# A change to a kernel

A Trainium2 kernel in raw Bass. Each change is traced through the code before it is run; then its result is given, and at the end why.

## The inputs

From the reference program:

~~~python
kernel_name = 'mk_conv_seq_d1_conv_nchw256_4e88a3'
~~~

The reference program's inputs, by name, type and shape:

~~~text
x: float32 [32, 256, 80, 80]
L0_conv_w1: float32 [128, 256]
L0_conv_bn1_g: float32 [128]
L0_conv_bn1_b: float32 [128]
L0_conv_bn1_m: float32 [128]
L0_conv_bn1_v: float32 [128]
L0_conv_router_w: float32 [4, 128]
L0_conv_router_b: float32 [4]
L0_conv_ew: float32 [4, 128, 128, 3, 3]
L0_conv_ebn_g: float32 [4, 128]
L0_conv_ebn_b: float32 [4, 128]
L0_conv_ebn_m: float32 [4, 128]
L0_conv_ebn_v: float32 [4, 128]
L0_conv_w3: float32 [256, 128]
L0_conv_bn3_g: float32 [256]
L0_conv_bn3_b: float32 [256]
L0_conv_bn3_m: float32 [256]
L0_conv_bn3_v: float32 [256]
~~~

## The kernel

This version passes the check below.

~~~python
from contextlib import ExitStack
from math import lcm
import concourse.bass as bass
from concourse import mybir
P = 128
F32 = mybir.dt.float32
F32R = mybir.dt.float32r
BF16 = mybir.dt.bfloat16
ACT = mybir.ActivationFunctionType
ALU = mybir.AluOpType
AX_X = mybir.AxisListType.X
BN_EPS = 0.001
CHUNK = 512
BLOCK = 32
QUARTERS = 4
HALF = CHUNK // 2
BLOCKS = HALF // BLOCK
PIECE = 640
PERIOD = 10
RING = PERIOD * CHUNK // PIECE
TOK_SLOTS = 5
HEAD = 4
LEAD = 6
LAG = 3
LATE_WEIGHTS_AT = -2
EARLY_PIECES = 3
TINY = 1.1754943508222875e-38
MIX_STEPS = 7
MIX_MUL = [1, 2, 4, 6]
MIX_ADD = [None, 3, 5, 7]
MIX_NEEDS = [None, 2, 4, 6]
GATE_TURNS = [["turned_logits", "diff", "beats", "rank", "top", "second_logit"],
              ["second", "gap", "weight", "rest", "low", "turned_gates"]]
GATE_OPS = GATE_TURNS[0] + GATE_TURNS[1]
GATE_AT = {name: n + 1 for n, name in enumerate(GATE_OPS)}
SIDE_TURNS = [["part_sum", "logits"], ["signed_tanh", "half_more"]]
SIDE_OPS = SIDE_TURNS[0] + SIDE_TURNS[1]
SIDE_AT = {name: n + 1 for n, name in enumerate(SIDE_OPS)}
PAIRS = PERIOD // 2
def moe_conv_kernel(
    nc: bass.Bass,
    x: bass.AP,
    w1: bass.AP,
    bn1_g: bass.AP,
    bn1_b: bass.AP,
    bn1_m: bass.AP,
    bn1_v: bass.AP,
    router_w: bass.AP,
    router_b: bass.AP,
    ew: bass.AP,
    ebn_g: bass.AP,
    ebn_b: bass.AP,
    ebn_m: bass.AP,
    ebn_v: bass.AP,
    w3: bass.AP,
    bn3_g: bass.AP,
    bn3_b: bass.AP,
    bn3_m: bass.AP,
    bn3_v: bass.AP,
    out: bass.AP,
):
    B, C1, H, W = x.shape
    C = w1.shape[0]
    C2 = w3.shape[0]
    E = router_w.shape[0]
    HW = H * W
    TAPS = ew.shape[3] * ew.shape[4]
    CENTER = TAPS // 2
    KC = C1 // P
    CO = C2 // P
    PARTS = 3
    NBN = 1 + E + CO
    n_chunks = B * HW // CHUNK
    n_pieces = B * HW // PIECE
    pieces_per_image = HW // PIECE
    sp_pieces = lcm(RING, pieces_per_image)
    sp_images = sp_pieces // pieces_per_image
    assert C == P and C1 == KC * P and C2 == CO * P and KC == 2 and CO == 2 and E == 4
    assert HW % PIECE == 0 and B * HW % CHUNK == 0 and n_chunks % PERIOD == 0 and n_chunks >= 2 * PERIOD
    assert n_pieces % sp_pieces == 0 and PIECE * RING == CHUNK * PERIOD
    x_v = x.rearrange("b (k p) h w -> b p k (h w)", p=P)
    out_v = out.rearrange("b (k p) h w -> b p k (h w)", p=P)
    ew_v = ew.rearrange("e o c h w -> o e (c h w)")
    w3_v = w3.rearrange("(j p) c -> p j c", p=P)
    ctx = ExitStack()
    with ctx:
        def sb(name, shape, dt=F32):
            return ctx.enter_context(nc.sbuf_tensor(name, shape, dt))
        def sem(name):
            return ctx.enter_context(nc.semaphore(name))
        x_ring = sb("x_ring", [P, KC, RING * PIECE])
        out_ring = sb("out_ring", [P, CO, RING * PIECE])
        x_hi = sb("x_hi", [P, 2, KC, CHUNK], F32R)
        x_lo = sb("x_lo", [P, 2, KC, CHUNK], F32R)
        tok_hi = sb("tok_hi", [P, TOK_SLOTS, CHUNK], F32R)
        tok_lo = sb("tok_lo", [P, TOK_SLOTS, CHUNK], F32R)
        y = sb("y", [P, E, CHUNK])
        acc = sb("acc", [P, E - 1, CHUNK])
        mix_hi = sb("mix_hi", [P, 2, CHUNK], F32R)
        mix_lo = sb("mix_lo", [P, 2, CHUNK], F32R)
        w1_raw = sb("w1_raw", [P, C1])
        w3_raw = sb("w3_raw", [P, CO, C])
        ew_raw = sb("ew_raw", [P, E, C * TAPS])
        rw_raw = sb("rw_raw", [E, C])
        w_scaled = sb("w_scaled", [P, KC + E + CO, P])
        wT_hi = sb("wT_hi", [P, KC + E + CO, P], F32R)
        wT_lo = sb("wT_lo", [P, KC + E + CO, P], F32R)
        router_both = sb("router_both", [P, QUARTERS * (P + BLOCK)], F32R)
        router_hi = sb("router_hi", [P, QUARTERS * (P + BLOCK)], F32R)
        bn_g = sb("bn_g", [P, NBN])
        bn_b = sb("bn_b", [P, NBN])
        bn_m = sb("bn_m", [P, NBN])
        bn_v = sb("bn_v", [P, NBN])
        bn_root = sb("bn_root", [P, NBN])
        bn_r = sb("bn_r", [P, NBN])
        bn_t = sb("bn_t", [P, NBN])
        bn_scale = sb("bn_scale", [P, NBN])
        shift = sb("shift", [P, NBN])
        rb = sb("rb", [P, E])
        tie = sb("tie", [P, E, E])
        turned_logits = sb("turned_logits", [P, BLOCKS, BLOCK])
        G8 = [P, BLOCKS, E]
        part_sum = sb("part_sum", G8)
        logits = sb("logits", G8)
        top = sb("top", [P, BLOCKS])
        second_logit = sb("second_logit", G8)
        gap = sb("gap", [P, BLOCKS])
        tanh_gap = sb("tanh_gap", [P, BLOCKS])
        half_sign = sb("half_sign", G8)
        half_more = sb("half_more", G8)
        half = sb("half", [P, 1])
        signed_tanh = sb("signed_tanh", G8)
        gate_parts = sb("gate_parts", [P, BLOCKS, BLOCK], BF16)
        gates_T = sb("gates_T", [P, PAIRS, HALF], BF16)
        select = sb("select", [P, QUARTERS * E, P], BF16)
        ident = sb("ident", [P, P])
        ps_tok = ctx.enter_context(nc.psum_tensor("ps_tok", [P, CHUNK], F32))
        ps_y = ctx.enter_context(nc.psum_tensor("ps_y", [P, 2, CHUNK], F32))
        ps_gate = ctx.enter_context(nc.psum_tensor("ps_gate", [P, 2, CHUNK], F32))
        ps_out = ctx.enter_context(nc.psum_tensor("ps_out", [P, CHUNK], F32))
        ps_logits = ctx.enter_context(nc.psum_tensor("ps_logits", [P, CHUNK], F32))
        ps_gating = ctx.enter_context(nc.psum_tensor("ps_gating", [P, CHUNK], F32))
        GW = BLOCKS * E
        logits_copy, rank, weight, rest = (
            ps_gating[:, k * GW:(k + 1) * GW].rearrange("p (b e) -> p b e", e=E) for k in range(4))
        diff, beats = (
            ps_gating[:, k * GW:(k + E) * GW].rearrange("p (b e f) -> p b e f", e=E, f=E) for k in (4, 4 + E))
        second = ps_gating[:, (4 + 2 * E) * GW:(4 + 2 * E) * GW + BLOCKS]
        both_hi = router_both[:, :].rearrange("p (q c) -> p q c", q=QUARTERS)[:, :, 0:E]
        both_lo = router_both[:, :].rearrange("p (q c) -> p q c", q=QUARTERS)[:, :, E:2 * E]
        hi_alone = router_hi[:, :].rearrange("p (q c) -> p q c", q=QUARTERS)[:, :, 0:E]
        parts = gate_parts[:, :, 0:E * PARTS].rearrange("p b (e t) -> p b e t", t=PARTS)
        params_in = sem("params_in")
        late_weights_in = sem("late_weights_in")
        consts_made = sem("consts_made")
        bn_step = sem("bn_step")
        root_made = sem("root_made")
        w_folded = sem("w_folded")
        w_turned = sem("w_turned")
        w_high = sem("w_high")
        w_ready = sem("w_ready")
        x_loaded = [sem(f"x_loaded{n}") for n in range(RING)]
        out_free = [sem(f"out_free{n}") for n in range(RING)]
        x_hi_made = sem("x_hi_made")
        x_lo_made = sem("x_lo_made")
        conv_done = sem("conv_done")
        tok_silu = sem("tok_silu")
        tok_hi_made = sem("tok_hi_made")
        tok_lo_made = sem("tok_lo_made")
        router_done = sem("router_done")
        gate_step = sem("gate_step")
        tanh_made = sem("tanh_made")
        part_made = sem("part_made")
        logits_copied = sem("logits_copied")
        sign_made = sem("sign_made")
        side_step = sem("side_step")
        expert_done = sem("expert_done")
        y_made = sem("y_made")
        gate_spread = sem("gate_spread")
        mix_step = sem("mix_step")
        mix_hi_made = sem("mix_hi_made")
        mix_lo_made = sem("mix_lo_made")
        out_done = [sem(f"out_done{j}") for j in range(CO)]
        out_silu = [sem(f"out_silu{j}") for j in range(CO)]
        res_added = sem("res_added")
        block = ctx.enter_context(nc.Block())
        PARAMS = 3 * 4 + 3
        ROUTER_TURN = KC
        HIGHS_AT = [t + (t > ROUTER_TURN) for t in range(KC + 1 + E + CO)]
        def shifted(i, o, n, by):
            return i, o + by, None if n is None else n + by
        def exists(n):
            return n is None or 0 <= n < n_chunks
        def has_before(n, least):
            return n is None or n >= least
        def count(i, o, each=1, plus=0):
            return i * (each * PERIOD) + (each * o + plus)
        def pairs(i, o, each=1, plus=0):
            return i * (each * PAIRS) + (each * (o // 2) + plus)
        def made(i, o, name):
            return pairs(i, o, len(GATE_OPS), GATE_AT[name])
        def side_made(i, o, name):
            return pairs(i, o, len(SIDE_OPS), SIDE_AT[name])
        def bank(o, e):
            return 1 - o % 2 if e == 2 else o % 2
        def rounds(i, o):
            return i + o // PERIOD
        def pieces_of(o):
            at = o % PERIOD * CHUNK
            return sorted({at // PIECE, (at + CHUNK - 1) // PIECE})
        def place(o):
            at = o % PERIOD * CHUNK
            return slice(at, at + CHUNK)
        def run_steps(engine, step, lead_in):
            for s in range(-LEAD, 0):
                lead_in(0, s, s)
            for s in range(HEAD):
                step(0, s, s)
            with engine.Fori(0, n_chunks // PERIOD - 1) as i:
                for u in range(PERIOD):
                    step(i, HEAD + u, None)
            for s in range(n_chunks - PERIOD + HEAD, n_chunks + LAG):
                step(s // PERIOD, s % PERIOD, s)
        @block.sync
        def _(sp):
            def load(image, k):
                ring = k % RING * PIECE
                off = k % pieces_per_image * PIECE
                sp.dma_start(x_ring[:, :, ring:ring + PIECE], x_v[image, :, :, off:off + PIECE])\
                    .then_inc(x_loaded[k % RING], 16)
            load(0, 0)
            with nc.allow_non_contiguous_dma(reason="batch norm parameters, once"):
                for dst, bn1, ebn, bn3 in ((bn_v, bn1_v, ebn_v, bn3_v), (bn_g, bn1_g, ebn_g, bn3_g),
                                           (bn_b, bn1_b, ebn_b, bn3_b), (bn_m, bn1_m, ebn_m, bn3_m)):
                    sp.dma_start(dst[:, 0:1], bn1.rearrange("(p a) -> p a", a=1)).then_inc(params_in, 16)
                    sp.dma_start(dst[:, 1:1 + E], ebn.rearrange("e p -> p e")).then_inc(params_in, 16)
                    sp.dma_start(dst[:, 1 + E:NBN], bn3.rearrange("(j p) -> p j", p=P)).then_inc(params_in, 16)
            sp.dma_start(rb[:, :], router_b.rearrange("(a e) -> a e", a=1).to_broadcast([P, E])).then_inc(params_in, 16)
            sp.dma_start(w1_raw[:, :], w1).then_inc(params_in, 16)
            sp.dma_start(rw_raw[:, :], router_w).then_inc(params_in, 16)
            for n in range(RING):
                sp.sem_inc(out_free[n], 16)
            def store(image, k):
                ring = k % RING * PIECE
                off = k % pieces_per_image * PIECE
                sp.dma_start(out_v[image, :, :, off:off + PIECE], out_ring[:, :, ring:ring + PIECE])\
                    .then_inc(out_free[k % RING], 16)
            def piece(i, k, more):
                last_chunk = -(-(k + 1) * PIECE // CHUNK) - 1
                sp.wait_ge(res_added, i * (sp_pieces * PIECE // CHUNK) + (last_chunk + 1))
                store(i * sp_images + k // pieces_per_image, k)
                if more:
                    load(i * sp_images + (k + RING) // pieces_per_image, k + RING)
            for k in range(1, RING):
                if k == EARLY_PIECES:
                    sp.dma_start(ew_raw[:, :, :], ew_v).then_inc(late_weights_in, 16)
                    sp.dma_start(w3_raw[:, :, :], w3_v).then_inc(late_weights_in, 16)
                load(0, k)
            sp_loops = n_pieces // sp_pieces
            if sp_loops > 1:
                with sp.Fori(0, sp_loops - 1) as i:
                    for k in range(sp_pieces):
                        piece(i, k, True)
            for k in range(sp_pieces):
                piece(sp_loops - 1, k, k + RING < sp_pieces)
            for n in range(RING):
                sp.wait_ge(out_free[n], 16 * (n_pieces // RING + 1))
        @block.gpsimd
        def _(pool):
            nc.gpsimd.memset(ident[:, :], 0.0).then_inc(consts_made, 1)
            nc.gpsimd.memset(select[:, :, :], 1.0).then_inc(consts_made, 1)
            nc.gpsimd.memset(half[:, :], 0.5).then_inc(consts_made, 1)
            nc.gpsimd.memset(tie[:, :, :], -TINY).then_inc(consts_made, 1)
            nc.gpsimd.memset(gate_parts[:, :, :], 0.0).then_inc(consts_made, 1)
            nc.gpsimd.memset(router_both[:, :].bitcast(F32), 0.0).then_inc(consts_made, 1)
            nc.gpsimd.memset(router_hi[:, :].bitcast(F32), 0.0).then_inc(consts_made, 1)
            pool.wait_ge(consts_made, 7)
            nc.gpsimd.affine_select(out=ident[:, :], in_=ident[:, :], compare_op=ALU.not_equal, fill=1.0, base=0,
                                    pattern=[[-1, P]], channel_multiplier=1).then_inc(consts_made, 1)
            nc.gpsimd.affine_select(out=tie[:, :, :], in_=tie[:, :, :], compare_op=ALU.is_gt, fill=0.0, base=0,
                                    pattern=[[1, E], [-1, E]], channel_multiplier=0).then_inc(consts_made, 1)
            for_parts = select[:, :, :].rearrange("p (q e) m -> p q e m", q=QUARTERS)
            nc.gpsimd.affine_select(out=for_parts, in_=for_parts, compare_op=ALU.is_ge, fill=0.0, base=0,
                                    pattern=[[-BLOCK, QUARTERS], [-PARTS, E], [0, P]], channel_multiplier=1)\
                .then_inc(consts_made, 1)
            pool.wait_ge(consts_made, 10)
            nc.gpsimd.affine_select(out=for_parts, in_=for_parts, compare_op=ALU.is_ge, fill=0.0, base=PARTS - 1,
                                    pattern=[[BLOCK, QUARTERS], [PARTS, E], [0, P]], channel_multiplier=-1)\
                .then_inc(consts_made, 1)
            def side_gate(i, o, n, turn):
                if not exists(n) or turn >= len(SIDE_TURNS[o % 2]):
                    return
                name = SIDE_TURNS[o % 2][turn]
                if name == "part_sum":
                    pool.wait_ge(gate_step, made(i, o, "turned_logits"))
                    nc.gpsimd.tensor_tensor(part_sum[:, :, :], turned_logits[:, :, 0:E],
                                            turned_logits[:, :, E:2 * E], ALU.add).then_inc(side_step, 1)
                elif name == "logits":
                    pool.wait_ge(side_step, side_made(i, o, "part_sum"))
                    nc.gpsimd.tensor_tensor(logits[:, :, :], part_sum[:, :, :],
                                            rb[:, :].unsqueeze(1).broadcast_to(G8), ALU.add).then_inc(side_step, 1)
                elif name == "signed_tanh":
                    pool.wait_ge(sign_made, pairs(i, o, 1, 1))
                    pool.wait_ge(tanh_made, pairs(i, o, 1, 1))
                    nc.gpsimd.tensor_tensor(signed_tanh[:, :, :], half_sign[:, :, :],
                                            tanh_gap[:, :].unsqueeze(2).broadcast_to(G8), ALU.mult)\
                        .then_inc(side_step, 1)
                elif name == "half_more":
                    pool.wait_ge(side_step, side_made(i, o, "signed_tanh"))
                    nc.gpsimd.tensor_tensor(half_more[:, :, :], signed_tanh[:, :, :],
                                            half[:, :].unsqueeze(2).broadcast_to(G8), ALU.add).then_inc(side_step, 1)
            def split_x(i, o, n):
                if exists(n):
                    pool.wait_ge(x_hi_made, count(i, o, 1, 1))
                    nc.gpsimd.tensor_tensor(x_lo[:, o % 2], x_ring[:, :, place(o)], x_hi[:, o % 2].bitcast(F32),
                                            ALU.subtract).then_inc(x_lo_made, 1)
            def residual(i, o, n):
                if exists(n):
                    for j in range(CO):
                        pool.wait_ge(out_silu[j], count(i, o, 1, 1))
                    nc.gpsimd.tensor_tensor(out_ring[:, :, place(o)], out_ring[:, :, place(o)],
                                            x_ring[:, :, place(o)], ALU.add).then_inc(res_added, 1)
            def lead_in(i, o, n):
                def at(by):
                    return shifted(i, o, n, by)
                side_gate(*at(2), 0)
                side_gate(*at(2), 1)
                split_x(*at(5))
            def step(i, o, n):
                def at(by):
                    return shifted(i, o, n, by)
                side_gate(*at(2), 0)
                side_gate(*at(2), 1)
                residual(*at(-2))
                split_x(*at(5))
            run_steps(pool, step, lead_in)
        @block.scalar
        def _(act):
            act.wait_ge(bn_step, 1)
            nc.scalar.activation(bn_root[:, :], bn_t[:, :], ACT.Sqrt).then_inc(root_made, 1)
            def high_x(i, o, n):
                if exists(n):
                    for ring in pieces_of(o):
                        act.wait_ge(x_loaded[ring], rounds(i, o) * 16 + 16)
                    if has_before(n, 2):
                        act.wait_ge(conv_done, count(i, o - 2, 1, 1))
                    nc.scalar.activation(x_hi[:, o % 2], x_ring[:, :, place(o)], ACT.Copy).then_inc(x_hi_made, 1)
            def token_silu(i, o, n):
                if exists(n):
                    act.wait_ge(conv_done, count(i, o, 1, 1))
                    nc.scalar.activation(ps_tok[:, :], ps_tok[:, :], ACT.Silu, bias=shift[:, 0:1]).then_inc(tok_silu, 1)
            def high_tokens(i, o, n):
                if exists(n):
                    act.wait_ge(tok_silu, count(i, o, 1, 1))
                    if has_before(n, TOK_SLOTS):
                        act.wait_ge(expert_done, count(i, o - TOK_SLOTS, E, E))
                    nc.scalar.activation(tok_hi[:, o % TOK_SLOTS], ps_tok[:, :], ACT.Copy).then_inc(tok_hi_made, 1)
            def copy_logits(i, o, n):
                if exists(n) and o % 2 == 0:
                    act.wait_ge(side_step, side_made(i, o, "logits"))
                    if has_before(n, 2):
                        act.wait_ge(gate_step, made(i, o - 2, "low"))
                    nc.scalar.activation(logits_copy, logits[:, :, :], ACT.Copy).then_inc(logits_copied, 1)
            def signs(i, o, n):
                if exists(n) and o % 2 == 0:
                    act.wait_ge(gate_step, made(i, o, "rank"))
                    nc.scalar.activation(half_sign[:, :, :], rank, ACT.Copy, bias=0.5, scale=-1.0)\
                        .then_inc(sign_made, 1)
            def gap_tanh(i, o, n):
                if exists(n) and o % 2 == 1:
                    act.wait_ge(gate_step, made(i, o, "gap"))
                    nc.scalar.activation(tanh_gap[:, :], gap[:, :], ACT.Tanh, scale=0.5).then_inc(tanh_made, 1)
            def high_gates(i, o, n):
                if exists(n) and o % 2 == 1:
                    act.wait_ge(gate_step, made(i, o, "weight"))
                    nc.scalar.activation(parts[:, :, :, 0], weight, ACT.Copy).then_inc(part_made, 1)
            def middle_gates(i, o, n):
                if exists(n) and o % 2 == 1:
                    act.wait_ge(gate_step, made(i, o, "rest"))
                    nc.scalar.activation(parts[:, :, :, 1], rest, ACT.Copy).then_inc(part_made, 1)
            def expert_silu(i, o, n, e):
                if exists(n):
                    act.wait_ge(expert_done, count(i, o, E, e + 1))
                    if has_before(n, 1):
                        act.wait_ge(mix_step, count(i, o - 1, MIX_STEPS, MIX_MUL[e]))
                    nc.scalar.activation(y[:, e], ps_y[:, e % 2], ACT.Silu, bias=shift[:, 1 + e:2 + e])\
                        .then_inc(y_made, 1)
            def high_mix(i, o, n):
                if exists(n):
                    act.wait_ge(mix_step, count(i, o, MIX_STEPS, MIX_STEPS))
                    if has_before(n, 2):
                        for j in range(CO):
                            act.wait_ge(out_done[j], count(i, o - 2, 1, 1))
                    nc.scalar.activation(mix_hi[:, o % 2], ps_gate[:, bank(o, E - 1)], ACT.Copy).then_inc(mix_hi_made, 1)
            def output_silu(i, o, n, j):
                if exists(n):
                    act.wait_ge(out_done[j], count(i, o, 1, 1))
                    for ring in pieces_of(o):
                        act.wait_ge(out_free[ring], rounds(i, o) * 16 + 16)
                    nc.scalar.activation(out_ring[:, j, place(o)], ps_out[:, :], ACT.Silu,
                                         bias=shift[:, 1 + E + j:2 + E + j]).then_inc(out_silu[j], 1)
            def lead_in(i, o, n):
                def at(by):
                    return shifted(i, o, n, by)
                high_x(*at(5))
                copy_logits(*at(2))
                gap_tanh(*at(2))
                high_gates(*at(2))
                token_silu(*at(4))
                middle_gates(*at(2))
                high_tokens(*at(4))
                signs(*at(2))
            def step(i, o, n):
                def at(by):
                    return shifted(i, o, n, by)
                expert_silu(*at(0), 0)
                expert_silu(*at(0), 1)
                output_silu(*at(-2), 0)
                high_mix(*at(-1))
                high_x(*at(5))
                copy_logits(*at(2))
                expert_silu(*at(0), 2)
                gap_tanh(*at(2))
                output_silu(*at(-2), 1)
                expert_silu(*at(0), 3)
                high_gates(*at(2))
                token_silu(*at(4))
                middle_gates(*at(2))
                high_tokens(*at(4))
                signs(*at(2))
            run_steps(act, step, lead_in)
        @block.vector
        def _(dve):
            bn_done = 0
            def link(instruction):
                nonlocal bn_done
                bn_done += 1
                instruction.then_inc(bn_step, 1)
                dve.wait_ge(bn_step, bn_done)
            dve.wait_ge(params_in, 16 * PARAMS)
            link(nc.vector.tensor_scalar(bn_t[:, :], bn_v[:, :], BN_EPS, None, ALU.add))
            dve.wait_ge(root_made, 1)
            link(nc.vector.reciprocal(bn_r[:, :], bn_root[:, :]))
            link(nc.vector.tensor_tensor(bn_t[:, :], bn_t[:, :], bn_r[:, :], ALU.mult))
            link(nc.vector.tensor_tensor(bn_t[:, :], bn_t[:, :], bn_r[:, :], ALU.mult))
            link(nc.vector.tensor_scalar(bn_t[:, :], bn_t[:, :], -0.5, 1.5, ALU.mult, ALU.add))
            link(nc.vector.tensor_tensor(bn_r[:, :], bn_r[:, :], bn_t[:, :], ALU.mult))
            link(nc.vector.tensor_tensor(bn_scale[:, :], bn_g[:, :], bn_r[:, :], ALU.mult))
            link(nc.vector.tensor_tensor(bn_t[:, :], bn_m[:, :], bn_scale[:, :], ALU.mult))
            link(nc.vector.tensor_tensor(shift[:, :], bn_b[:, :], bn_t[:, :], ALU.subtract))
            def fold(m, raw, b):
                nc.vector.tensor_scalar(w_scaled[:, m], raw, bn_scale[:, b:b + 1], None, ALU.mult).then_inc(w_folded, 1)
            def split_weights(t, m):
                turned = ps_y[:, t % 2, 0:P]
                dve.wait_ge(w_turned, t + 1)
                nc.vector.tensor_copy(wT_hi[:, m], turned).then_inc(w_high, 1)
                dve.wait_ge(w_high, HIGHS_AT[t] + 1)
                nc.vector.tensor_tensor(wT_lo[:, m], turned, wT_hi[:, m].bitcast(F32), ALU.subtract)\
                    .then_inc(w_ready, 1)
            for k in range(KC):
                fold(k, w1_raw[:, k * P:(k + 1) * P], 0)
            for k in range(KC):
                split_weights(k, k)
            t = ROUTER_TURN
            turned = ps_y[:, t % 2, 0:E].unsqueeze(1).broadcast_to([P, QUARTERS, E])
            dve.wait_ge(consts_made, 11)
            dve.wait_ge(w_turned, t + 1)
            nc.vector.tensor_copy(both_hi, turned).then_inc(w_high, 1)
            nc.vector.tensor_copy(hi_alone, turned).then_inc(w_high, 1)
            dve.wait_ge(w_high, HIGHS_AT[t] + 2)
            nc.vector.tensor_tensor(both_lo, turned, both_hi.bitcast(F32), ALU.subtract).then_inc(w_ready, 1)
            def late_weights():
                dve.wait_ge(late_weights_in, 16 * 2)
                for e in range(E):
                    raw = ew_raw[:, e].rearrange("p (c t) -> p c t", t=TAPS)[:, :, CENTER]
                    fold(KC + e, raw, 1 + e)
                for j in range(CO):
                    fold(KC + E + j, w3_raw[:, j], 1 + E + j)
                for m in range(KC, KC + E + CO):
                    split_weights(m + 1, m)
            all_pairs = [P, BLOCKS, E, E]
            def gate(i, o, n, turn):
                if not exists(n) or turn >= len(GATE_TURNS[o % 2]):
                    return
                name = GATE_TURNS[o % 2][turn]
                if name == "turned_logits":
                    dve.wait_ge(router_done, count(i, o + 1, 1, 1))
                    nc.vector.transpose(turned_logits[:, :, :].rearrange("p b c -> p (b c)"), ps_logits[:, 0:HALF])\
                        .then_inc(gate_step, 1)
                elif name == "diff":
                    dve.wait_ge(logits_copied, pairs(i, o, 1, 1))
                    nc.vector.tensor_tensor(
                        diff, logits_copy.unsqueeze(2).broadcast_to(all_pairs),
                        logits[:, :, :].unsqueeze(3).broadcast_to(all_pairs), ALU.subtract).then_inc(gate_step, 1)
                elif name == "beats":
                    dve.wait_ge(gate_step, made(i, o, "diff"))
                    nc.vector.tensor_tensor(
                        beats, diff, tie[:, :, :].unsqueeze(1).broadcast_to(all_pairs),
                        ALU.is_gt).then_inc(gate_step, 1)
                elif name == "rank":
                    dve.wait_ge(gate_step, made(i, o, "beats"))
                    nc.vector.tensor_reduce(rank, beats, AX_X, ALU.add).then_inc(gate_step, 1)
                elif name == "top":
                    dve.wait_ge(side_step, side_made(i, o, "logits"))
                    nc.vector.tensor_reduce(top[:, :], logits[:, :, :], AX_X, ALU.max).then_inc(gate_step, 1)
                elif name == "second_logit":
                    dve.wait_ge(gate_step, made(i, o, "rank"))
                    dve.wait_ge(sign_made, pairs(i, o, 1, 1))
                    nc.vector.scalar_tensor_tensor(
                        second_logit[:, :, :], rank, 1.0, logits[:, :, :], ALU.is_equal,
                        ALU.mult).then_inc(gate_step, 1)
                elif name == "second":
                    dve.wait_ge(gate_step, made(i, o, "second_logit"))
                    nc.vector.tensor_reduce(second, second_logit[:, :, :], AX_X, ALU.add).then_inc(gate_step, 1)
                elif name == "gap":
                    dve.wait_ge(gate_step, made(i, o, "second"))
                    nc.vector.tensor_tensor(gap[:, :], top[:, :], second, ALU.subtract).then_inc(gate_step, 1)
                elif name == "weight":
                    dve.wait_ge(side_step, side_made(i, o, "half_more"))
                    nc.vector.scalar_tensor_tensor(
                        weight, rank, 2.0, half_more[:, :, :], ALU.is_lt,
                        ALU.mult).then_inc(gate_step, 1)
                elif name == "rest":
                    dve.wait_ge(gate_step, made(i, o, "weight"))
                    dve.wait_ge(part_made, pairs(i, o, 2, 1))
                    nc.vector.tensor_tensor(rest, weight, parts[:, :, :, 0],
                                            ALU.subtract).then_inc(gate_step, 1)
                elif name == "low":
                    dve.wait_ge(gate_step, made(i, o, "rest"))
                    dve.wait_ge(part_made, pairs(i, o, 2, 2))
                    nc.vector.tensor_tensor(parts[:, :, :, 2], rest, parts[:, :, :, 1],
                                            ALU.subtract).then_inc(gate_step, 1)
                elif name == "turned_gates":
                    dve.wait_ge(gate_step, made(i, o, "low"))
                    nc.vector.transpose(gates_T[:, o // 2 % PAIRS], gate_parts[:, :, :].rearrange("p b c -> p (b c)"))\
                        .then_inc(gate_step, 1)
            def low_tokens(i, o, n):
                if exists(n):
                    dve.wait_ge(tok_hi_made, count(i, o, 1, 1))
                    nc.vector.tensor_tensor(tok_lo[:, o % TOK_SLOTS], ps_tok[:, :],
                                            tok_hi[:, o % TOK_SLOTS].bitcast(F32), ALU.subtract)\
                        .then_inc(tok_lo_made, 1)
            def mul(i, o, n, e):
                if exists(n):
                    dve.wait_ge(y_made, count(i, o, E, e + 1))
                    dve.wait_ge(gate_spread, count(i, o, E, e + 1))
                    where = acc[:, 0] if e == 0 else ps_gate[:, bank(o, e)]
                    nc.vector.tensor_tensor(where, y[:, e], ps_gate[:, bank(o, e)], ALU.mult).then_inc(mix_step, 1)
            def add(i, o, n, e):
                if exists(n):
                    dve.wait_ge(mix_step, count(i, o, MIX_STEPS, MIX_NEEDS[e]))
                    where = acc[:, e] if e < E - 1 else ps_gate[:, bank(o, e)]
                    nc.vector.tensor_tensor(where, ps_gate[:, bank(o, e)], acc[:, e - 1], ALU.add).then_inc(mix_step, 1)
            def low_mix(i, o, n):
                if exists(n):
                    dve.wait_ge(mix_hi_made, count(i, o, 1, 1))
                    nc.vector.tensor_tensor(mix_lo[:, o % 2], ps_gate[:, bank(o, E - 1)], mix_hi[:, o % 2].bitcast(F32),
                                            ALU.subtract).then_inc(mix_lo_made, 1)
            def lead_in(i, o, n):
                def at(by):
                    return shifted(i, o, n, by)
                if n == LATE_WEIGHTS_AT:
                    late_weights()
                gate(*at(2), 0)
                gate(*at(2), 1)
                gate(*at(2), 2)
                gate(*at(2), 3)
                gate(*at(2), 4)
                gate(*at(2), 5)
                low_tokens(*at(4))
            def step(i, o, n):
                def at(by):
                    return shifted(i, o, n, by)
                mul(*at(0), 0)
                gate(*at(2), 0)
                low_mix(*at(-1))
                mul(*at(0), 1)
                gate(*at(2), 1)
                add(*at(0), 1)
                mul(*at(0), 2)
                gate(*at(2), 2)
                add(*at(0), 2)
                gate(*at(2), 3)
                mul(*at(0), 3)
                gate(*at(2), 4)
                gate(*at(2), 5)
                low_tokens(*at(4))
                add(*at(0), 3)
            run_steps(dve, step, lead_in)
        @block.tensor
        def _(pe):
            def turn_weights(t, m):
                pe.wait_ge(w_folded, m + 1)
                if t >= 2:
                    pe.wait_ge(w_ready, t - 1)
                nc.tensor.transpose(ps_y[:, t % 2, 0:P], w_scaled[:, m], ident[:, :]).then_inc(w_turned, 1)
            pe.wait_ge(consts_made, 11)
            for k in range(KC):
                turn_weights(k, k)
            t = ROUTER_TURN
            pe.wait_ge(params_in, 16 * PARAMS)
            pe.wait_ge(w_ready, t - 1)
            nc.tensor.transpose(ps_y[:, t % 2, 0:E], rw_raw[:, :], ident[0:E, 0:E]).then_inc(w_turned, 1)
            pe.wait_ge(w_ready, t + 1)
            def late_weights():
                for m in range(KC, KC + E + CO):
                    turn_weights(m + 1, m)
                pe.wait_ge(w_ready, KC + E + CO + 1)
            def product(where, m0, hi, lo):
                terms = []
                for k in range(len(hi)):
                    terms += [(wT_hi[:, m0 + k], hi[k]), (wT_lo[:, m0 + k], hi[k]), (wT_hi[:, m0 + k], lo[k])]
                for t, (w, v) in enumerate(terms):
                    last = nc.tensor.matmul(where, w, v, start=(t == 0), stop=(t == len(terms) - 1))
                return last
            def conv(i, o, n):
                if exists(n):
                    pe.wait_ge(x_lo_made, count(i, o, 1, 1))
                    if has_before(n, 1):
                        pe.wait_ge(tok_lo_made, count(i, o - 1, 1, 1))
                    product(ps_tok[:, :], 0, [x_hi[:, o % 2, k] for k in range(KC)],
                            [x_lo[:, o % 2, k] for k in range(KC)]).then_inc(conv_done, 1)
            def router(i, o, n):
                if exists(n):
                    pe.wait_ge(tok_lo_made, count(i, o, 1, 1))
                    if o % 2 == 0 and has_before(n, 2):
                        pe.wait_ge(gate_step, made(i, o - 2, "turned_logits"))
                    for part in range(2):
                        q = o % 2 * 2 + part
                        tokens = slice(part * HALF, (part + 1) * HALF)
                        weights = slice(q * P, (q + 1) * P)
                        nc.tensor.matmul(ps_logits[:, 0:HALF], router_both[:, weights],
                                         tok_hi[:, o % TOK_SLOTS, tokens], start=(q == 0), stop=False)
                        last = nc.tensor.matmul(ps_logits[:, 0:HALF], router_hi[:, weights],
                                                tok_lo[:, o % TOK_SLOTS, tokens], start=False,
                                                stop=(q == QUARTERS - 1))
                    last.then_inc(router_done, 1)
            def expert(i, o, n, e):
                if exists(n):
                    if e >= 2 or has_before(n, 1):
                        pe.wait_ge(y_made, count(i, o, E, e - 1))
                    product(ps_y[:, e % 2], KC + e, [tok_hi[:, o % TOK_SLOTS]], [tok_lo[:, o % TOK_SLOTS]])\
                        .then_inc(expert_done, 1)
            def spread(i, o, n, e):
                if exists(n):
                    if e == 0:
                        pe.wait_ge(gate_step, made(i, o, "turned_gates"))
                    if e == 0 and has_before(n, 1):
                        pe.wait_ge(mix_step, count(i, o - 1, MIX_STEPS, MIX_ADD[2]))
                    if e == 1:
                        pe.wait_ge(mix_step, count(i, o, MIX_STEPS, MIX_MUL[0]))
                    if e == 2 and has_before(n, 1):
                        pe.wait_ge(mix_lo_made, count(i, o - 1, 1, 1))
                    if e == 3:
                        pe.wait_ge(mix_step, count(i, o, MIX_STEPS, MIX_ADD[1]))
                    for part in range(2):
                        last = nc.tensor.matmul(ps_gate[:, bank(o, e), part * HALF:(part + 1) * HALF],
                                                select[:, (o % 2 * 2 + part) * E + e],
                                                gates_T[:, o // 2 % PAIRS], start=True, stop=True)
                    last.then_inc(gate_spread, 1)
            def output(i, o, n, j):
                if exists(n):
                    pe.wait_ge(mix_lo_made, count(i, o, 1, 1))
                    if j > 0:
                        pe.wait_ge(out_silu[j - 1], count(i, o, 1, 1))
                    elif has_before(n, 1):
                        pe.wait_ge(out_silu[CO - 1], count(i, o - 1, 1, 1))
                    product(ps_out[:, :], KC + E + j, [mix_hi[:, o % 2]], [mix_lo[:, o % 2]]).then_inc(out_done[j], 1)
            def lead_in(i, o, n):
                def at(by):
                    return shifted(i, o, n, by)
                router(*at(3))
                conv(*at(4))
                if n == LATE_WEIGHTS_AT:
                    late_weights()
            def step(i, o, n):
                def at(by):
                    return shifted(i, o, n, by)
                expert(*at(0), 0)
                expert(*at(0), 1)
                output(*at(-2), 0)
                spread(*at(0), 0)
                expert(*at(0), 2)
                router(*at(3))
                expert(*at(0), 3)
                spread(*at(0), 1)
                output(*at(-2), 1)
                spread(*at(0), 2)
                conv(*at(4))
                spread(*at(0), 3)
            run_steps(pe, step, lead_in)
_INS = ["x", "L0_conv_w1", "L0_conv_bn1_g", "L0_conv_bn1_b", "L0_conv_bn1_m", "L0_conv_bn1_v",
        "L0_conv_router_w", "L0_conv_router_b", "L0_conv_ew", "L0_conv_ebn_g", "L0_conv_ebn_b",
        "L0_conv_ebn_m", "L0_conv_ebn_v", "L0_conv_w3", "L0_conv_bn3_g", "L0_conv_bn3_b",
        "L0_conv_bn3_m", "L0_conv_bn3_v"]
def kernel(**inputs):
    import numpy as _np
    import concourse.bacc as _bacc
    from concourse import mybir as _mybir
    from concourse.bass_utils import run_bass_kernel_spmd as _run
    nc = _bacc.Bacc("TRN2", target_bir_lowering=False, num_devices=1)
    arrays, args = {}, []
    for name in _INS:
        a = _np.ascontiguousarray(inputs[name])
        arrays[f"in_{name}_dram"] = a
        args.append(nc.dram_tensor(f"in_{name}_dram", a.shape, _mybir.dt.from_np(a.dtype), kind="ExternalInput").ap())
    shape = inputs["x"].shape
    args.append(nc.dram_tensor("out_0_dram", shape, _mybir.dt.float32, kind="ExternalOutput").ap())
    moe_conv_kernel(nc, *args)
    r = _run(nc, [arrays], core_ids=[0])
    return r.results[0]["out_0_dram"]
~~~

## The check

Each version is built for the chip and then run in the instruction-level simulator with its race detector on. The run must end, and the outputs must be finite and agree with the reference within bounds. A version can fail by a data race, a semaphore race, a deadlock, NaN or inf, wrong values, a read of memory that it has not written, or a refusal by the build. The simulator fills memory that was never written with NaN and refuses most reads of bytes that still belong to an earlier tile.

## Change 1, to the kernel above

~~~diff
--- before.py
+++ after.py
@@ -96,6 +96,7 @@
         tok_lo = sb("tok_lo", [P, TOK_SLOTS, CHUNK], F32R)
         y = sb("y", [P, E, CHUNK])
         acc = sb("acc", [P, E - 1, CHUNK])
+        mix = sb("mix", [P, 2, CHUNK])
         mix_hi = sb("mix_hi", [P, 2, CHUNK], F32R)
         mix_lo = sb("mix_lo", [P, 2, CHUNK], F32R)
         w1_raw = sb("w1_raw", [P, C1])
@@ -201,8 +202,8 @@
             return pairs(i, o, len(GATE_OPS), GATE_AT[name])
         def side_made(i, o, name):
             return pairs(i, o, len(SIDE_OPS), SIDE_AT[name])
-        def bank(o, e):
-            return 1 - o % 2 if e == 2 else o % 2
+        def bank(e):
+            return e % 2
         def rounds(i, o):
             return i + o // PERIOD
         def pieces_of(o):
@@ -314,6 +315,11 @@
                     pool.wait_ge(x_hi_made, count(i, o, 1, 1))
                     nc.gpsimd.tensor_tensor(x_lo[:, o % 2], x_ring[:, :, place(o)], x_hi[:, o % 2].bitcast(F32),
                                             ALU.subtract).then_inc(x_lo_made, 1)
+            def low_mix(i, o, n):
+                if exists(n):
+                    pool.wait_ge(mix_hi_made, count(i, o, 1, 1))
+                    nc.gpsimd.tensor_tensor(mix_lo[:, o % 2], mix[:, o % 2], mix_hi[:, o % 2].bitcast(F32),
+                                            ALU.subtract).then_inc(mix_lo_made, 1)
             def residual(i, o, n):
                 if exists(n):
                     for j in range(CO):
@@ -331,6 +337,7 @@
                     return shifted(i, o, n, by)
                 side_gate(*at(2), 0)
                 side_gate(*at(2), 1)
+                low_mix(*at(-1))
                 residual(*at(-2))
                 split_x(*at(5))
             run_steps(pool, step, lead_in)
@@ -391,7 +398,7 @@
                     if has_before(n, 2):
                         for j in range(CO):
                             act.wait_ge(out_done[j], count(i, o - 2, 1, 1))
-                    nc.scalar.activation(mix_hi[:, o % 2], ps_gate[:, bank(o, E - 1)], ACT.Copy).then_inc(mix_hi_made, 1)
+                    nc.scalar.activation(mix_hi[:, o % 2], mix[:, o % 2], ACT.Copy).then_inc(mix_hi_made, 1)
             def output_silu(i, o, n, j):
                 if exists(n):
                     act.wait_ge(out_done[j], count(i, o, 1, 1))
@@ -543,19 +550,16 @@
             def mul(i, o, n, e):
                 if exists(n):
                     dve.wait_ge(y_made, count(i, o, E, e + 1))
-                    dve.wait_ge(gate_spread, count(i, o, E, e + 1))
-                    where = acc[:, 0] if e == 0 else ps_gate[:, bank(o, e)]
-                    nc.vector.tensor_tensor(where, y[:, e], ps_gate[:, bank(o, e)], ALU.mult).then_inc(mix_step, 1)
+                    dve.wait_ge(gate_spread, count(i, o, E // 2, e // 2 + 1))
+                    where = acc[:, 0] if e == 0 else ps_gate[:, bank(e)]
+                    nc.vector.tensor_tensor(where, y[:, e], ps_gate[:, bank(e)], ALU.mult).then_inc(mix_step, 1)
             def add(i, o, n, e):
                 if exists(n):
                     dve.wait_ge(mix_step, count(i, o, MIX_STEPS, MIX_NEEDS[e]))
-                    where = acc[:, e] if e < E - 1 else ps_gate[:, bank(o, e)]
-                    nc.vector.tensor_tensor(where, ps_gate[:, bank(o, e)], acc[:, e - 1], ALU.add).then_inc(mix_step, 1)
-            def low_mix(i, o, n):
-                if exists(n):
-                    dve.wait_ge(mix_hi_made, count(i, o, 1, 1))
-                    nc.vector.tensor_tensor(mix_lo[:, o % 2], ps_gate[:, bank(o, E - 1)], mix_hi[:, o % 2].bitcast(F32),
-                                            ALU.subtract).then_inc(mix_lo_made, 1)
+                    if e == E - 1 and has_before(n, 2):
+                        dve.wait_ge(mix_lo_made, count(i, o - 2, 1, 1))
+                    where = acc[:, e] if e < E - 1 else mix[:, o % 2]
+                    nc.vector.tensor_tensor(where, ps_gate[:, bank(e)], acc[:, e - 1], ALU.add).then_inc(mix_step, 1)
             def lead_in(i, o, n):
                 def at(by):
                     return shifted(i, o, n, by)
@@ -573,19 +577,18 @@
                     return shifted(i, o, n, by)
                 mul(*at(0), 0)
                 gate(*at(2), 0)
-                low_mix(*at(-1))
                 mul(*at(0), 1)
                 gate(*at(2), 1)
                 add(*at(0), 1)
+                gate(*at(2), 2)
+                gate(*at(2), 3)
                 mul(*at(0), 2)
-                gate(*at(2), 2)
+                gate(*at(2), 4)
                 add(*at(0), 2)
-                gate(*at(2), 3)
                 mul(*at(0), 3)
-                gate(*at(2), 4)
                 gate(*at(2), 5)
+                add(*at(0), 3)
                 low_tokens(*at(4))
-                add(*at(0), 3)
             run_steps(dve, step, lead_in)
         @block.tensor
         def _(pe):
@@ -641,22 +644,20 @@
                         pe.wait_ge(y_made, count(i, o, E, e - 1))
                     product(ps_y[:, e % 2], KC + e, [tok_hi[:, o % TOK_SLOTS]], [tok_lo[:, o % TOK_SLOTS]])\
                         .then_inc(expert_done, 1)
-            def spread(i, o, n, e):
-                if exists(n):
-                    if e == 0:
+            def spread(i, o, n, two):
+                if exists(n):
+                    if two == 0:
                         pe.wait_ge(gate_step, made(i, o, "turned_gates"))
-                    if e == 0 and has_before(n, 1):
-                        pe.wait_ge(mix_step, count(i, o - 1, MIX_STEPS, MIX_ADD[2]))
-                    if e == 1:
-                        pe.wait_ge(mix_step, count(i, o, MIX_STEPS, MIX_MUL[0]))
-                    if e == 2 and has_before(n, 1):
-                        pe.wait_ge(mix_lo_made, count(i, o - 1, 1, 1))
-                    if e == 3:
+                        if has_before(n, 1):
+                            pe.wait_ge(mix_step, count(i, o - 1, MIX_STEPS, MIX_ADD[3]))
+                    else:
                         pe.wait_ge(mix_step, count(i, o, MIX_STEPS, MIX_ADD[1]))
-                    for part in range(2):
-                        last = nc.tensor.matmul(ps_gate[:, bank(o, e), part * HALF:(part + 1) * HALF],
-                                                select[:, (o % 2 * 2 + part) * E + e],
-                                                gates_T[:, o // 2 % PAIRS], start=True, stop=True)
+                    for part, e in ((0, 2 * two), (1, 2 * two + 1), (1, 2 * two), (0, 2 * two + 1)):
+                        q = o % 2 * 2 + part
+                        rows = slice(q * BLOCK, (q + 1) * BLOCK)
+                        last = nc.tensor.matmul(ps_gate[:, bank(e), part * HALF:(part + 1) * HALF],
+                                                select[rows, q * E + e], gates_T[rows, o // 2 % PAIRS],
+                                                start=True, stop=True)
                     last.then_inc(gate_spread, 1)
             def output(i, o, n, j):
                 if exists(n):
@@ -683,11 +684,9 @@
                 expert(*at(0), 2)
                 router(*at(3))
                 expert(*at(0), 3)
+                output(*at(-2), 1)
                 spread(*at(0), 1)
-                output(*at(-2), 1)
-                spread(*at(0), 2)
                 conv(*at(4))
-                spread(*at(0), 3)
             run_steps(pe, step, lead_in)
 _INS = ["x", "L0_conv_w1", "L0_conv_bn1_g", "L0_conv_bn1_b", "L0_conv_bn1_m", "L0_conv_bn1_v",
         "L0_conv_router_w", "L0_conv_router_b", "L0_conv_ew", "L0_conv_ebn_g", "L0_conv_ebn_b",
~~~

### Trace

1. The diff, hunk by hunk.
 - `mix` [P, 2, CHUNK] F32 is new in SBUF: 2*512*4 = 4096 bytes per partition.
 - `bank(e)` is now `e % 2`, so e=0,2 use bank 0 of `ps_gate` and e=1,3 bank 1.
 - `low_mix` moves to Pool, reading `mix` and `mix_hi`, writing `mix_lo`, incrementing `mix_lo_made`; it sits between the side gates and `residual`.
 - `high_mix` reads `mix[:, o % 2]`.
 - `mul` waits on `gate_spread` at 2 per chunk; `add` 3 writes `mix` after a wait on `mix_lo_made` of o-2.
 - The DVE step is reordered: gates 2 and 3 before mul 2, `low_tokens` last.
 - `spread` works on pairs, four K=32 matmuls on rows `q*BLOCK`, one increment.
 - The PE step has `output(1)` before `spread(1)`, then `conv`.

2. Space. x_ring and out_ring are 40960 bytes each, x_hi/x_lo 16384, tok_hi/tok_lo 20480, y 8192, acc 6144, mix_hi/mix_lo 8192, ew_raw 18432 for nine taps; weights, router, select and the rest are near 35000. With `mix` the total is about 199000 bytes, against roughly 212992 usable (the Trainium skill, SBUF). There is room of more than 5 KiB.

3. Values of the K=32 matmuls. `select[rows, q*E+e]` holds ones only at partitions q*32 + 3e + 0..2, by the two `affine_select` bounds. The old 128-row product had zero weights outside quarter q, so dropping those rows loses nothing. `gates_T[rows, slot]` is [32, 256]: the blockwise transpose leaves gate components of quadrant q in partitions 32q..32q+31. For even o, part 0 uses q=0 and part 1 q=1; for odd o, q=2 and 3. The output half is `part*HALF`. All four (part, e) combinations appear in `((0, 2*two), (1, 2*two+1), (1, 2*two), (0, 2*two+1))`, so both banks are full.

4. Legality: operands start at 0, 32, 64 and 96, on both `select` and `gates_T` alike. The Trainium skill on TensorE lists 0/32/64/96 as row tile starts. Output starts at partition 0 with 128 columns. bf16 in, F32 PSUM out. The Pool `tensor_tensor` has only SBUF operands, with an F32R output as in `split_x`. Nothing here calls for a refusal.

5. Do two row tiles write one bank at once? The Trainium skill on PSUM warns that writes from different row tiles may not hit one bank together. For q=0,1: M1 is row 0, bank 0; M2 row 32, bank 1; M3 row 32, bank 0; M4 row 0, bank 1. M1 and M2 may overlap, in different banks. M3 shares M2's rows, so it follows M2; matmuls finish in program order, so M1 is out of bank 0 by the time M2 is finished. M4 starts no earlier than M3, thus behind M2 in bank 1. M3 and M4 overlap in different banks. The alternation closes this, and M4, the last to complete, carries the increment. Each `start=True` clears bits that no later accumulation uses.

6. `ps_gate` reuse. `mix_step` per chunk: mul0=1, mul1=2, add1=3, mul2=4, add2=5, mul3=6, add3=7; the DVE order still gives these. Chunk 0: `spread` 0 waits on turned_gates only; `gate_spread`=1; mul0 and mul1 wait for 1. `spread` 1 waits for 3, so the reads of both banks are over; `gate_spread`=2, and mul2, mul3 wait for 2. Chunk 1: pair 0 waits for 7, after add3 read bank 1; mul0 waits for 3. Chunk 7: mul0 waits for 15. Between add1 and mul2 the DVE runs gates 2 and 3, which touch `ps_gating`, not `ps_gate`. No overlap remains.

7. `mix`, `mix_hi`, `mix_lo`. add3(0) writes slot 0 and gives 7; `high_mix(0)` waits for 7; Pool `low_mix(0)` waits for `mix_hi_made` 1, behind both. add3(2) waits for `mix_lo_made` 1, which follows both readers of slot 0. `mix_lo` slot 0 is rewritten by Pool at chunk 2: is `output(0)` finished reading it? `high_mix(2)` waits on both `out_done` at 1 before it gives `mix_hi_made` 3, and Pool waits for 3. The chain closes. In the loop o=4..13 with PERIOD even keeps the parity.

8. Deadlock, even step s (gates of s+2). turned_logits needs `router(s+3)`, behind `spread` 0 and expert 2 on PE; those need only y of expert 0 and step s-1 work. Pool adds logits, ACT copies them, diff, beats, rank follow. mul2 needs silu 2 and `spread` 1, which needs add1, already issued before. second_logit needs `signs`, at the end of ACT's step; ACT gets there through silu 3 and `token_silu(s+4)`, which needs `conv` after `spread` 1. None needs mul3 or add3 of s.

9. Deadlock, odd step. Now weight and rest come before mul2. Weight needs half_more on Pool, from `gap_tanh` after silu 2; expert 2 precedes `spread` 1. Rest needs `high_gates`, behind `output_silu(s-2, 1)` and silu 3 on ACT. Would `output(s-2, 1)` sit behind `spread` 1? It now comes before, and even `spread` 1 needs only add1. silu 3 needs expert 3, also earlier. Low needs `middle_gates`, after `token_silu`, hence `conv`; that waits for `tok_lo` of s+3, a step older. No cycle.

10. Pool and add3. Pool's `low_mix(s-1)` needs `high_mix(s-1)`, which ACT issues early in step s from mix_step of s-1. add3(s) waits for `low_mix(s-2)`, in Pool's step s-1. `output(s-2)` waits for the same one. The tail runs to s = n_chunks+2, so `low_mix` (at n_chunks) and `residual` (n_chunks+1) finish.

11. The gate chain on `ps_gating` keeps its waits: diff behind `logits_copied`, second_logit behind `sign_made`, rest and low behind `part_made`. Reordering among muls removes none. `low_tokens` after add3 still waits on `tok_hi_made`, and `conv` of the next chunk on `tok_lo_made`.

12. Weighing: no fault was found. The riskiest new access is the pair of row tiles sharing each `ps_gate` bank, closed by the crossed order in `for part, e in (...)`; second is the operand start at partition 96, which the skill allows. The forecast is a pass.

Verdict before the run: it passes the check (chance of passing: 85 in 100).

### Result

The version failed with a data race.

~~~text
PsumBankConflict: PSUM bank conflict (core 0): PE WRITE(ps_gate) and the earlier PE WRITE(ps_gate) both use PSUM bank 3, partitions 0-31, and nothing orders them: the earlier instruction is PE instruction #52 and engine PE is only synchronized with PE instructions through #45. PSUM collision: two Tensor Engine matmuls from different row tiles (stationary operands at SBUF partitions 0 and 32, tiling mode 32x128) write the same PSUM bank quadrant (partitions 0-127 and 0-127) without ordering. The PE array runs different row tiles of one tiling mode concurrently; on trn2 this is NRT error 1004 (PSUM_COLLISION) at 4 or more fp32 columns per matmul and silently wrong sums at 1-2 columns.
Prior Instruction I-3155 :  PE Matmult wait:S[gate_step]>=12 out=[dt.float32@ps_gate_set:[[1024, 128], [1, 256]]] in=[dt.bfloat16@gates_T_set:[[1280, 32], [1, 256]], dt.bfloat16@select_set:[[2048, 32], [1, 128]]] start_tensor_calc=True stop_tensor_calc=True tile_size=(32, 128) tile_position=(0, 0) 
Current Instruction I-3157 :  PE Matmult out=[dt.float32@ps_gate_set+256:[[1024, 128], [1, 256]]] in=[dt.bfloat16@gates_T_set+40960:[[1280, 32], [1, 256]], dt.bfloat16@select_set+66048:[[2048, 32], [1, 128]]] start_tensor_calc=True stop_tensor_calc=True tile_size=(32, 128) tile_position=(32, 0) 
~~~

## Trying a fix

The message names two PE writes to `ps_gate`, both in PSUM bank 3: I-3155 with its stationary operand at SBUF partition 0, output at offset 0, and I-3157 with it at partition 32, output at +256. In `spread` of chunk 0 these are the first and third turns, (part 0, e=0) and (part 1, e=0). Step 5 saw this pair and closed it by order of issue and completion, but the third turn follows only the second, and nothing makes it wait for the first. The new `for part, e in (...)` line with `select[rows, ...]` sets it off. Turns two and four share the other bank in the same way, in every pair and chunk. A repair must order turns three and four behind the completion of one and two; a counted PE wait keeps the crossed pairs.

~~~diff
--- before.py
+++ after.py
@@ -179,4 +179,5 @@
         y_made = sem("y_made")
         gate_spread = sem("gate_spread")
+        gate_tiles = sem("gate_tiles")
         mix_step = sem("mix_step")
         mix_hi_made = sem("mix_hi_made")
@@ -653,5 +654,8 @@
                     else:
                         pe.wait_ge(mix_step, count(i, o, MIX_STEPS, MIX_ADD[1]))
-                    for part, e in ((0, 2 * two), (1, 2 * two + 1), (1, 2 * two), (0, 2 * two + 1)):
+                    for turn, (part, e) in enumerate(((0, 2 * two), (1, 2 * two + 1),
+                                                      (1, 2 * two), (0, 2 * two + 1))):
+                        if turn == 2:
+                            pe.wait_ge(gate_tiles, count(i, o, E, 2 * two + 2))
                         q = o % 2 * 2 + part
                         rows = slice(q * BLOCK, (q + 1) * BLOCK)
@@ -659,4 +663,6 @@
                                                 select[rows, q * E + e], gates_T[rows, o // 2 % PAIRS],
                                                 start=True, stop=True)
+                        if turn < 2:
+                            last.then_inc(gate_tiles, 1)
                     last.then_inc(gate_spread, 1)
             def output(i, o, n, j):
~~~

Turns one and two each increment `gate_tiles`, four per chunk, and turn three waits for 2, 4, 6 and so on, so both banks are free of the other row tile. Later increments come after the wait in PE order. No deadlock arises, since both counted matmuls are already issued. The remaining risk is that `gate_spread`, given by turn four alone, must cover turn three in the other row tile; completion in program order supports that. A hidden second fault elsewhere weighs less. Chance of passing: 85 in 100.

The patched version passed the check.

The run confirms that the counted wait on `gate_tiles` removes the conflict; the patched version was not run on a chip. It is a cure: the first and second turns complete before the third starts. It gives up overlap between the crossed pairs, and holding the third turn behind the second is more than the banks ask. "A repair must order turns three and four" is too strong: separate banks per row tile would also do.

## Why change 1 failed

The rule is on the Trainium skill's PSUM page: different row tiles may not write one bank at the same time, and software has to order them. Before the change both matmuls of a spread used all 128 rows, one row tile, so queue order was enough.

On a chip the unordered pattern is a hazard by that rule. Whether the crossed order would really keep the writes apart in time is not run.

The trace in hindsight. Step 5 asked the right question and closed it wrongly: "matmuls finish in program order, so M1 is out of bank 0 by the time M2 is finished", with M3 held behind M2 because both use row 32. Completion in order is on the TensorE page, but a start behind an earlier finish does not follow from it: the drain of one matmul overlaps the fill of the next. "The alternation closes this" therefore rested on timing. The patched version keeps the crossed order and adds the wait that step 5 took for granted. Step 12 repeated the slip as "closed by the crossed order", though it named the right access as the riskiest.

Step 4 looked at the row starts for legality only. Step 8 is right that ACT reaches `signs` only after silu 3 and `token_silu`, and the reordered steps ran to the end in the patched version. Step 2's "near 35000" is high: by the printed shapes those tensors come to about 30000 bytes, so its conclusion that `mix` fits still stands.

To carry over. When matmuls run in different row tiles of one tiling mode, list the PSUM bank and quadrants of each one's output: two such row tiles writing the same PSUM bank quadrant need the later write to wait for the completion of the earlier one, or separate banks or quadrants; interleaving the issue order does not count as ordering.
